# A change to a kernel

A Trainium2 kernel in raw Bass. Each change is traced through the code before it is run; then its result is given, and at the end why.

## The inputs

From the reference program:

~~~python
kernel_name = 'mk_decoder_preln_d1_seqx_r8_3d35d0'
~~~

The reference program's inputs, by name, type and shape:

~~~text
x: float32 [64, 128, 128]
ctx_1024: float32 [64, 120, 128]
mask_Bx1xS2x1_bk0: bool [64, 1, 120, 1]
L0_attn_W_DQ: float32 [128, 32]
L0_attn_W_UQ: float32 [32, 128]
L0_attn_W_QR: float32 [32, 64]
L0_attn_W_DKV: float32 [128, 32]
L0_attn_W_UK: float32 [32, 128]
L0_attn_W_UV: float32 [32, 128]
L0_attn_W_KR: float32 [128, 4]
L0_attn_W_O: float32 [128, 128]
L0_xattn_q1W: float32 [128, 128]
L0_xattn_w1W: float32 [128, 128]
L0_xattn_o1W: float32 [128, 128]
L0_xattn_q2W: float32 [128, 128]
L0_xattn_w2W: float32 [128, 128]
L0_xattn_o2W: float32 [128, 128]
L0_xattn_ffW1: float32 [128, 512]
L0_xattn_ffb1: float32 [512]
L0_xattn_ffW2: float32 [512, 128]
L0_xattn_ffb2: float32 [128]
L0_xattn_g1: float32 [128]
L0_xattn_b1: float32 [128]
L0_xattn_g2: float32 [128]
L0_xattn_b2: float32 [128]
L0_xattn_g3: float32 [128]
L0_xattn_b3: float32 [128]
L0_ffn_router_w: float32 [16, 128]
L0_ffn_router_b: float32 [16]
L0_ffn_expert_w: float32 [16, 128, 128]
~~~

## The kernel

This version passes the check below. Parts that the changes do not touch are left out, as marked.

~~~python
import math
from contextlib import ExitStack
import numpy as np
import concourse.bass as bass
from concourse import mybir
F32 = mybir.dt.float32
F16 = mybir.dt.float16
BF16 = mybir.dt.bfloat16
U8 = mybir.dt.uint8
ALU = mybir.AluOpType
ACT = mybir.ActivationFunctionType
AX = mybir.AxisListType.X
B, S, D = 64, 128, 128
SC = 120
H, DH, DR, DL = 16, 8, 4, 32
FF = 4 * D
E, TOPK = 16, 6
NJ, NG = 4, H // 4
QW = 4
NQ = B // QW
# ... lines 21 to 27 stand in the diff
MQ, MK, MV, MR = 0, H * DH, 2 * H * DH, 3 * H * DH
MEND = MR + H * DR + DR
ROWS_MLA = 2 * (DH + DR)
MLA, SA, CA = 0, 1, 2
LEAD = 16
class Signal:
    def __init__(self, sem, base=0):
        self.sem, self.base = sem, LEAD + base
    def at(self, n):
        return self.base + n
def apart(eng):
    eng.nop(nofuse=True)
def decoder_kernel(nc, a, out):
    ctx = ExitStack()
    with ctx:
        def sb(name, shape, dt=F32):
            return ctx.enter_context(nc.sbuf_tensor(name, shape, dt))
# ... lines 45 to 48 left out
        X = sb("X", [128, B, D])
        Y = sb("Y", [128, B, D])
        T = sb("T", [128, B, 128])
        L = sb("L", [128, B, E])
        id32 = sb("id32", [128, 128])
        id16 = sb("id16", [128, 128], F16)
        idb = sb("idb", [128, 128], BF16)
        cosT = sb("cosT", [128, DR])
        nsin = sb("nsin", [128, DR // 2])
        psin = sb("psin", [128, DR // 2])
# ... lines 59 to 65 stand in the diff
        w_uq = sb("w_uq", [DL, H * DH + H * DR])
        w_ukv = sb("w_ukv", [DL, 2 * H * DH])
        w_mla = sb("w_mla", [128, MEND])
        w_raw = sb("w_raw", [128, 4, D])
        w_x1 = sb("w_x1", [128, 2, D])
        w_x2 = sb("w_x2", [128, 2, D])
        w_o = sb("w_o", [128, 3, D])
# ... lines 73 to 76 left out
        gb = sb("gb", [128, 6, D])
# ... lines 78 to 88 left out
        st6 = sb("st6", [128, 2, 6])
        mv = sb("mv", [128, 2, 2])
        veps = sb("veps", [128, 2])
        rstd = sb("rstd", [128, 2])
        xn = sb("xn", [128, 2, D])
        cx = sb("cx", [SC, 2, D])
        xnT = sb("xnT", [128, 2, 256])
# ... lines 96 to 99 left out
        QK = sb("QK", [128, 2, 3, H, 32], F16)
        QKT = sb("QKT", [128, 2, 3, NG, 128], F16)
        V = sb("V", [128, 2, H, 32])
        negm = sb("negm", [128, 2, NJ, 32], BF16)
        mT = sb("mT", [128, 2, 128], BF16)
        nmr = sb("nmr", [128, 2, SC], BF16)
        P = sb("P", [128, 2, NJ, NG, 128])
        OT = sb("OT", [128, 2, NG * 128])
        rden = sb("rden", [128, 2, H])
        O = sb("O", [128, 2, D])
        OTT = sb("OTT", [128, 2, 128])
        st6c = sb("st6c", [128, 2, 6])
        mvc = sb("mvc", [128, 2, 2])
        vepsc = sb("vepsc", [128, 2])
        rstdc = sb("rstdc", [128, 2])
        r0 = sb("r0", [128, 2, D])
        r1 = sb("r1", [128, 2, D])
        r2 = sb("r2", [128, 2, D])
        SS = ps("SS", [128, NJ, NG, 128])
        B0 = ps("B0", [128, 512])
        B1 = ps("B1", [128, 2, NG, 128], F16)
        B2 = ps("B2", [128, 512])
# ... lines 122 to 127 stand in the diff
        s_init, s_small = sem("init_done"), sem("small_transposed")
        s_wt, s_wtc, s_wf, s_wfc = (sem(n) for n in
                                    ("wd_transposed", "wd_copied", "wf_product", "wf_copied"))
        s_mr, s_prep2, s_prep = sem("mask_terms"), sem("later_weights_ready"), sem("weights_ready")
        per_batch = {
# ... lines 133 to 139 stand in the diff
            "took": (1, 1, 1), "statsc": (0, 1, 1), "aggrc": (0, 1, 1), "vepsc": (0, 1, 1),
            "rstdc": (0, 1, 1), "nrm": (0, 1, 1), "gain": (0, 1, 1), "done": (0, 1, 1)}
        attn_sem = {n: sem(f"attn_{n}") for n in per_batch}
        sems = [{n: Signal(attn_sem[n], B * sum(c[:k])) for n, c in per_batch.items()} for k in range(3)]
        s_ctx = [sem("ctx_loaded0"), sem("ctx_loaded1")]
        NW2 = 4 + 2 + 4 + 6 + 3
        block = ctx.enter_context(nc.Block())
        def pe_step(pe, p, norm, proj, soft, vals, outp):
            q = 1 - p
# ... lines 149 to 154 stand in the diff
                for u in range(2):
                    for g in range(NG):
                        for j in (2 * u, 2 * u + 1):
                            if k == MLA:
                                r = slice(32 * j, 32 * j + ROWS_MLA)
                                pe.matmul(SS[:, j, g, :], QKT[r, p, 1, g, :], QKT[r, p, 0, g, :],
                                          start=True, stop=False)
                                mm = pe.matmul(SS[:, j, g, :], QKT[r, p, 2, g, :], QKT[r, p, 0, g, :],
                                               start=False, stop=True)
                            else:
                                r = slice(32 * j, 32 * j + 32)
                                pe.matmul(SS[0:nk, j, g, :], sel[32 * j:32 * j + NG, g, 0:nk],
                                          mT[32 * j:32 * j + NG, p, :], start=True, stop=False)
# ... lines 168 to 197 stand in the diff
                pe.transpose(B3[:, 0:128], xn[:, q, :], id32[:]).then_inc(m["xnT_ps"].sem, 1)
# ... lines 199 to 221 stand in the diff
                pe.wait_ge(m["xnT"].sem, m["xnT"].at(s + 2))
                pe.wait_ge(m["lo"].sem, m["lo"].at(s + 1))
                if k == MLA:
                    pe.matmul(B0[:, 0:MEND], xnT[:, q, 0:128], w_mla[:], start=True, stop=True
                              ).then_inc(m["proj"].sem, 1)
                elif k == SA:
                    pe.matmul(B0[:, 0:256], xnT[:, q, 0:128], w_x1[:].rearrange("p a n -> p (a n)"),
                              start=True, stop=True).then_inc(m["proj"].sem, 1)
                else:
# ... lines 231 to 251 stand in the diff
                pe.wait_ge(m["lo"].sem, m["lo"].at(s + 2))
                if outp:
                    pe.wait_ge(sems[outp[0]]["took"].sem, sems[outp[0]]["took"].at(outp[1] - 1))
                for t in range(2):
                    n = 128 if t == 0 else nk
                    for g in range(NG):
                        mm = pe.transpose(B1[:, t, g, 0:n],
                                          QK[0:n, q, t, 4 * g:4 * g + 4, :].rearrange("t h r -> t (h r)"),
                                          id16[0:n, 0:n])
                mm.then_inc(m["qkT_ps"].sem, 1)
# ... lines 262 to 282 stand in the diff
                m, nk = sems[k], SC if k == CA else S
                act.wait_ge(m["ST"].sem, m["ST"].at(2 * s + u + 1))
                act.wait_ge(m["PV"].sem, m["PV"].at(s - 1))
                o = P[0:nk, p, 2 * u:2 * u + 2].rearrange("k j g q -> k (j g q)")
                src = SS[0:nk, 2 * u:2 * u + 2].rearrange("k j g q -> k (j g q)")
                if k == CA:
                    apart(act)
                    act.activation(o, src, ACT.Exp, bias=maskbias[:, bass.ds(s, 1)], scale=SCALE_X
                                   ).then_inc(m["exp"].sem, 1)
# ... lines 292 to 319 stand in the diff
                                   B0[:, 0:MV].rearrange("t (a h d) -> t a h d", a=2, d=DH),
                                   ACT.Copy).then_inc(m["hi"].sem, 1)
                    act.activation(V[:, q, :, 0:DH], B0[:, MV:MR].rearrange("t (h d) -> t h d", d=DH),
                                   ACT.Copy).then_inc(m["v"].sem, 1)
                else:
                    qv = B0[:, 0:128].rearrange("t (h o d) -> t h o d", o=1, d=DH).broadcast_to([128, H, 2, DH])
                    act.activation(QK[:, q, 0, :, 0:2 * DH].rearrange("t h (r d) -> t h r d", r=2), qv,
                                   ACT.Copy).then_inc(m["hi"].sem, 1)
                    if k == CA:
                        act.wait_ge(m["lo"].sem, m["lo"].at(s))
# ... lines 330 to 332 left out
                    act.activation(V[0:nk, q, :, 0:DH], B0[0:nk, 128:256].rearrange("t (h d) -> t h d", d=DH),
                                   ACT.Copy).then_inc(m["v"].sem, 1)
                    if k == CA:
                        act.wait_ge(m["kf"].sem, m["kf"].at(s + 2))
                        src = kf[0:nk, q, :]
                    else:
                        src = B0[0:nk, 128:256]
# ... lines 340 to 354 stand in the diff
                m = sems[MLA]
                v.wait_ge(m["exp"].sem, m["exp"].at(2 * s + u + 1))
                for j in (2 * u, 2 * u + 1):
                    ins = v.scalar_tensor_tensor(P[:, p, j], P[:, p, j], P_LO,
# ... lines 359 to 364 stand in the diff
                for u in range(2):
                    v.wait_ge(m["S"].sem, m["S"].at(2 * s + u + 1))
                    v.wait_ge(m["mT_ps"].sem, m["mT_ps"].at(s - 1))
                    v.tensor_reduce(negm[:, p, 2 * u:2 * u + 2, 0:NG], SS[:, 2 * u:2 * u + 2, :, 0:nk],
                                    AX, ALU.max, negate=True).then_inc(m["max"].sem, 1)
            if outp:
                k, s = outp
                m, i = sems[k], s - 2
                v.wait_ge(m["wo"].sem, m["wo"].at(s - 1))
                if k == MLA:
                    v.tensor_tensor(X[:, i, :], B1f[:, 0:128], X[:, i, :], ALU.add).then_inc(m["took"].sem, 1)
                else:
                    v.wait_ge(m["nrm"].sem, m["nrm"].at(s - 3))
# ... lines 378 to 422 stand in the diff
                v.wait_ge(m["hi"].sem, m["hi"].at((1 if k == MLA else 2) * (s + 2)))
                v.wait_ge(m["v"].sem, m["v"].at(s + 2))
                if k == MLA:
                    x = B0[:, MR:MEND].rearrange("t (h d) -> t h d", d=DR)
                    x2 = B0[:, MR:MEND].rearrange("t (h c e) -> t h c e", e=2, c=DR // 2)
                    y2 = rt2[:, q].rearrange("t h (c e) -> t h c e", e=2)
                    n = [128, H + 1, DR // 2]
# ... lines 430 to 432 left out
                    v.tensor_tensor(y2[:, :, :, 1], x2[:, :, :, 0], psin[:].unsqueeze(1).broadcast_to(n),
                                    ALU.mult).then_inc(m["t1"].sem, 1)
# ... lines 435 to 438 left out
                    v.wait_ge(m["lo"].sem, m["lo"].at(s))
                    v.tensor_tensor(rr[:, q], rt1[:, q], rt2[:, q], ALU.add).then_inc(m["rot"].sem, 1)
# ... lines 441 to 444 left out
                    v.tensor_copy(QK[:, q, 1, :, DH:DH + DR], kr).then_inc(m["rhi"].sem, 1)
# ... lines 446 to 448 left out
                    v.tensor_tensor(QK[:, q, 1, :, 2 * DH + DR:ROWS_MLA], kr, QK[:, q, 1, :, DH:DH + DR],
                                    ALU.subtract).then_inc(m["lo"].sem, 1)
                else:
                    ksrc = kf[0:nk, q, :] if k == CA else B0[0:nk, 128:256]
                    bc = lambda z, n: z.rearrange("t (h o d) -> t h o d", o=1, d=DH).broadcast_to([n, H, 2, DH])
                    v.tensor_tensor(QK[:, q, 0, :, 2 * DH:32].rearrange("t h (r d) -> t h r d", r=2),
                                    bc(B0[:, 0:128], 128),
                                    QK[:, q, 0, :, 0:2 * DH].rearrange("t h (r d) -> t h r d", r=2),
                                    ALU.subtract)
# ... lines 458 to 510 stand in the diff
                v.wait_ge(m["rstd"].sem, m["rstd"].at(s + 3))
                v.wait_ge(m["xnT_ps"].sem, m["xnT_ps"].at(s + 1))
                if k == SA:
# ... lines 514 to 524 stand in the diff
                k, s = norm
                m = sems[k]
                if isinstance(s, int):
                    po.wait_ge(sems[SA]["done"].sem, sems[SA]["done"].at(s + 3))
# ... lines 529 to 543 stand in the diff
                po.wait_ge(m["aggrc"].sem, m["aggrc"].at(s - 1))
                po.wait_ge(m["rstdc"].sem, m["rstdc"].at(s - 3))
                apart(po)
                po.tensor_scalar(vepsc[:, p:p + 1], mvc[:, p, 1:2], LN_EPS, None, ALU.add
                                 ).then_inc(m["vepsc"].sem, 1)
                po.wait_ge(m["vepsc"].sem, m["vepsc"].at(s - 1))
# ... lines 550 to 566 stand in the diff
                po.wait_ge(m["xn"].sem, m["xn"].at(s + 3))
                apart(po)
                po.tensor_copy(Y[:, s + 2, :], xn[:, p, :]).then_inc(m["nm"].sem, 1)
            if norm and norm[0] == CA:
                k, s = norm
                m = sems[k]
                po.wait_ge(m["S"].sem, m["S"].at(2 * (s + 1)))
                apart(po)
                po.tensor_copy(nmr[:, p, :], mask_terms[:, s + 2, :]).then_inc(m["nm"].sem, 1)
# ... lines 576 to 601 left out
        NHC = FF // 128
# ... lines 603 to 616 left out
        def mlp_pool_step(po, s, p, runs):
            q = 1 - p
            if runs(1):
                po.wait_ge(f["yT_ps"].sem, f["yT_ps"].at(s))
                po.tensor_copy(yb[:, q], Y[:, bass.ds(QW * (s + 1), QW), :]).then_inc(f["y"].sem, 1)
            if runs(-1):
                for ag, ve, rs in (("ag", "ve", "rs"), ("ag2", "ve2", "rs2")):
                    po.wait_ge(f[ag].sem, f[ag].at(s))
                    apart(po)
                    po.tensor_scalar(ve4[:], mv8[:, :, 1], LN_EPS, None, ALU.add).then_inc(f[ve].sem, 1)
# ... lines 627 to 629 left out
        def mlp_pe_step(pe, s, p, runs):
            q = 1 - p
            if runs(1):
# ... lines 633 to 635 left out
                for b in range(QW):
                    mm = pe.transpose(B0[:, b * 128:(b + 1) * 128], yb[:, q, b, :], id32[:])
                mm.then_inc(f["yT_ps"].sem, 1)
            if runs(-1):
                pe.wait_ge(f["o"].sem, f["o"].at(s))
                pe.wait_ge(f["r"].sem, f["r"].at(s - 1))
                for b in range(QW):
                    mm = pe.transpose(B3[:, b * 128:(b + 1) * 128], oT[:, q, b * 128:(b + 1) * 128], id32[:])
                mm.then_inc(f["b_ps"].sem, 1)
# ... lines 645 to 650 left out
            if runs(-2):
                pe.wait_ge(f["n2"].sem, f["n2"].at(s - 1))
                pe.wait_ge(f["t"].sem, f["t"].at(s - 2))
                for b in range(QW):
                    mm = pe.transpose(B1f[:, b * 128:(b + 1) * 128], t2[:, b, :], id32[:])
                mm.then_inc(f["t_ps"].sem, 1)
            if runs(0):
                pe.wait_ge(f["o"].sem, f["o"].at(s))
                for c in range(NHC):
                    pe.wait_ge(f["h"].sem, f["h"].at(NHC * s + c + 1))
                    mm = pe.matmul(B2[:], w_f2[:, c, :], hT[:, p, c, :], start=(c == 0), stop=(c == NHC - 1))
                mm.then_inc(f["o_ps"].sem, 1)
            if runs(-2):
# ... lines 664 to 668 left out
                for b in range(QW):
                    mm = pe.matmul(B0[:, b * E:(b + 1) * E], tT[:, p, b * 128:(b + 1) * 128], w_r[:],
# ... lines 671 to 768 left out
        def moe_gates(v, s, p):
# ... lines 770 to 794 left out
            v.tensor_scalar(g6[:, :, 1], g6[:, :, 0], MOE_EPS, None, ALU.add).then_inc(e["s6e"].sem, 1)
            v.wait_ge(e["s6e"].sem, e["s6e"].at(s + 1))
            v.reciprocal(g6[:, :, 2], g6[:, :, 1]).then_inc(e["r6"].sem, 1)
            v.wait_ge(e["r6"].sem, e["r6"].at(s + 1))
            v.tensor_tensor(gsel[:], graw[:], bc(g6[:, :, 2]), ALU.mult).then_inc(e["g1"].sem, 1)
            v.wait_ge(e["g1"].sem, e["g1"].at(s + 1))
            v.tensor_reduce(g6[:, :, 3], gsel[:], AX, ALU.add).then_inc(e["ga"].sem, 1)
# ... lines 802 to 805 left out
            v.reciprocal(g6[:, :, 1], g6[:, :, 0]).then_inc(e["gr"].sem, 1)
            v.wait_ge(e["gr"].sem, e["gr"].at(s + 1))
            v.wait_ge(e["sc"].sem, e["sc"].at(QW * (s - 1)))
            v.tensor_tensor(gate[:, p], gsel[:], bc(g6[:, :, 1]), ALU.mult).then_inc(e["gate"].sem, 1)
# ... lines 810 to 842 left out
        def moe_pool_step(po, s, p, runs):
# ... lines 844 to 848 left out
            if runs(0):
                for b in range(QW):
# ... lines 851 to 853 left out
                    po.tensor_tensor(padd[:, b2], sc[:, b2, 0:4], sc[:, b2, 4:8], ALU.add).then_inc(e["p1"].sem, 1)
# ... lines 855 to 859 left out
                    po.tensor_tensor(psum3[:, b2], padd[:, b2, 0], padd[:, b2, 1], ALU.add).then_inc(e["p3"].sem, 1)
        def moe_dve_step(v, s, p, runs):
            if runs(1):
                moe_logits(v, s + 1)
            if runs(0):
                v.wait_ge(e["gate"].sem, e["gate"].at(s + 1))
                for b in range(QW):
# ... lines 867 to 869 left out
                    for x in range(ND):
                        src = bank(b2, x // 4)[:, x % 4 * D:(x % 4 + 1) * D]
# ... lines 872 to 883 left out
                    v.scalar_tensor_tensor(ob[:, b2, :], acc[:, b2, (ND - 1) % 2, :], epsT[:, p, b:b + 1],
                                           psum3[:, b2], ALU.add, ALU.add).then_inc(e["out"].sem, 1)
            elif runs(1):
                moe_gates(v, s + 1, 1 - p)
        def moe_store(sp):
# ... lines 889 to 893 left out
            for b2 in range(2):
                sp.wait_ge(e_st[b2], 16 * (B // 2))
        @block.vector
        def _(v):
            v.memset(QK[:].rearrange("p a t h r -> p (a t h r)").bitcast(F32), 0.0)
            v.memset(V[:], 0.0).then_inc(s_init, 1)
# ... lines 900 to 906 stand in the diff
            v.tensor_copy(id16[:], id32[:])
            v.tensor_copy(idb[:], id32[:])
            v.tensor_copy(sel[:], sel32[:].unsqueeze(2).broadcast_to([128, NG, 128])).then_inc(s_init, 1)
            v.wait_ge(s_wt, 1)
            v.tensor_copy(w_dT[:, 0, :], B0[0:DL, 0:128])
# ... lines 912 to 915 left out
            v.tensor_copy(w_mla[:, MK:MR], B3[:, 0:256]).then_inc(s_prep, 1)
# ... lines 917 to 932 left out
            for k in (SA, CA):
                seam(v, dve_step, k)
                if k == SA:
                    v.wait_ge(sems[MLA]["took"].sem, sems[MLA]["took"].at(B))
                steady(v, dve_step, k)
            seam(v, dve_step, CA + 1)
            v.wait_ge(sems[CA]["done"].sem, sems[CA]["done"].at(B))
# ... lines 940 to 942 left out
        def warm_up(pe, k):
            pe.wait_ge(sems[k]["lo"].sem, sems[k]["lo"].at(3))
# ... lines 945 to 947 left out
        def _(pe):
# ... lines 949 to 951 left out
            pe.transpose(B0[0:DL, 128:256], w_dqkv[:, DL:2 * DL], id32[:]).then_inc(s_wt, 1)
            pe.wait_ge(s_wtc, 1)
            pe.matmul(B2[:, 0:192], w_dT[:, 0, :], w_uq[:], start=True, stop=True)
            pe.matmul(B3[:, 0:256], w_dT[:, 1, :], w_ukv[:], start=True, stop=True).then_inc(s_wf, 1)
# ... lines 956 to 960 left out
            pe.wait_ge(sems[MLA]["lo"].sem, sems[MLA]["lo"].at(B - 1))
            pe.transpose(B0[0:SC, 320:320 + B], mask_f[:], id32[0:B, 0:B])
            pe.transpose(B0[:, 256:256 + E], w_rt[:], id32[0:E, 0:E]).then_inc(s_small, 1)
# ... lines 964 to 969 left out
            pe.wait_ge(sems[CA]["done"].sem, sems[CA]["done"].at(B))
# ... lines 971 to 974 left out
        def _(act):
# ... lines 976 to 979 left out
            for k in (SA, CA):
                seam(act, act_step, k)
                if k == SA:
                    act.activation(mask_terms[:].rearrange("p b t -> p (b t)"),
                                   mask_rows[:].rearrange("p b t -> p (b t)"),
                                   ACT.Copy, scale=MASKED).then_inc(s_mr, 1)
                steady(act, act_step, k)
            seam(act, act_step, CA + 1)
            act.wait_ge(sems[CA]["done"].sem, sems[CA]["done"].at(B))
# ... lines 989 to 992 left out
        def _(po):
# ... lines 994 to 1004 left out
            po.wait_ge(sems[CA]["done"].sem, sems[CA]["done"].at(B))
# ... lines 1006 to 1084 left out
~~~

## The check

Each version is built for the chip and then run in the instruction-level simulator with its race detector on. The run must end, and the outputs must be finite and agree with the reference within bounds. A version can fail by a data race, a semaphore race, a deadlock, NaN or inf, wrong values, a read of memory that it has not written, or a refusal by the build. The simulator fills memory that was never written with NaN and refuses most reads of bytes that still belong to an earlier tile. The race detector takes semaphore waits and drains, with what follows from them, as order. Queue order serves between TensorE's matmuls and transposes, except in the row-tile case below; on another engine it does not order a compute instruction's write after an earlier compute instruction's read, whatever the distance. It also counts as data races, when nothing orders them, two engines on one PSUM bank and 32-partition quadrant, reads included; two matmuls from different row tiles of one tiling mode into one bank and quadrant; and two Pool instructions in which different Q7 cores both read or both write the same 16 partitions, the cores being counted from each operand's start partition. A wait on an engine's compute instruction covers its earlier compute instructions. Most reads of SBUF or PSUM bytes last written under another tensor's name are refused, padding included.

## Change 1, to the kernel above

~~~diff
--- before.py
+++ after.py
@@ -21,7 +21,7 @@
 LN_EPS = 1e-5
 MOE_EPS = 1e-10
 CLIP = 80.0
-MASKED = -1e9
+MASKED = -998244352.0
 SCALE_MLA = 1.0 / math.sqrt(DH + DR)
 SCALE_X = 1.0 / math.sqrt(DH)
 P_LO = math.exp(-CLIP * SCALE_MLA)
@@ -59,7 +59,7 @@
         causal = sb("causal", [128, 128])
         sel32 = sb("sel32", [128, NG])
         sel = sb("sel", [128, NG, 128], BF16)
-        onesb = sb("onesb", [128, 128], BF16)
+        mean = sb("mean", [128, 128], BF16)
         neghalf = sb("neghalf", [128, 4])
         w_dqkv = sb("w_dqkv", [128, 2 * DL])
         w_dT = sb("w_dT", [DL, 2, 128])
@@ -122,6 +122,7 @@
         B3 = ps("B3", [128, 512])
         B1f = B1[:].rearrange("r t g k -> r (t g k)").bitcast(F32)
         B3b = B3[:, 256:320].bitcast(BF16)
+        B3k = B3[:, 128:384].bitcast(F16)
         s_x0, s_x1 = sem("x_first"), sem("x_rest")
         s_c, s_w, s_w2, s_m = (sem(n) for n in
                                ("consts_loaded", "mla_weights_loaded", "weights_loaded", "mask_loaded"))
@@ -133,7 +134,7 @@
             "stats": (1, 1, 0), "aggr": (1, 1, 0), "veps": (1, 1, 0), "rstd": (1, 1, 0), "xn": (1, 1, 1),
             "xnT_ps": (1, 1, 1), "xnT": (1, 1, 1), "proj": (1, 1, 1), "v": (1, 1, 1), "kf": (0, 0, 1),
             "hi": (1, 2, 2), "lo": (1, 1, 1), "t1": (1, 0, 0), "rot": (1, 0, 0), "rhi": (1, 0, 0),
-            "kb": (1, 0, 0), "qkT_ps": (2, 1, 1), "qkT_ps2": (1, 0, 0), "qkT": (1, 1, 1), "nm": (0, 1, 1),
+            "kb": (1, 0, 0), "kbT_ps": (1, 0, 0), "kbT": (1, 0, 0), "qkT_ps": (1, 1, 1), "qkT": (1, 1, 1), "nm": (0, 1, 1),
             "S": (0, 2, 2), "max": (0, 2, 2), "mT_ps": (0, 1, 1), "mT": (0, 1, 1), "ST": (2, 2, 2),
             "exp": (2, 2, 2), "clip": (2, 0, 0), "PV": (1, 1, 1), "OT": (1, 1, 1), "OTt": (1, 1, 1),
             "rden": (1, 1, 1), "O": (1, 1, 1), "O_ps": (1, 1, 1), "OTT": (1, 1, 1), "wo": (1, 1, 1),
@@ -149,6 +150,7 @@
             def score_pass(k, s, m, nk):
                 if k == MLA:
                     pe.wait_ge(m["qkT"].sem, m["qkT"].at(s + 1))
+                    pe.wait_ge(m["kbT"].sem, m["kbT"].at(s + 1))
                     pe.wait_ge(m["exp"].sem, m["exp"].at(2 * s))
                 else:
                     pe.wait_ge(m["mT"].sem, m["mT"].at(s + 1))
@@ -168,30 +170,18 @@
                                 mm = pe.matmul(SS[0:nk, j, g, :], QKT[r, p, 1, g, 0:nk], QKT[r, p, 0, g, :],
                                                start=False, stop=True)
                     mm.then_inc(m["ST"].sem, 1)
-            if soft and soft[0] != MLA:
-                k, s = soft
-                m, nk = sems[k], SC if k == CA else S
-                pe.wait_ge(m["qkT"].sem, m["qkT"].at(s + 1))
-                if k == CA:
-                    pe.wait_ge(m["nm"].sem, m["nm"].at(s + 1))
-                pe.wait_ge(m["exp"].sem, m["exp"].at(2 * s))
-                for u in range(2):
-                    for g in range(NG):
-                        for j in (2 * u, 2 * u + 1):
-                            r = slice(32 * j, 32 * j + 32)
-                            if k == CA:
-                                pe.matmul(SS[:, j, g, 0:nk], onesb[32 * j:32 * j + 1, :],
-                                          nmr[32 * j:32 * j + 1, p, :], start=True, stop=False)
-                            mm = pe.matmul(SS[:, j, g, 0:nk], QKT[r, p, 0, g, :], QKT[r, p, 1, g, 0:nk],
-                                           start=(k != CA), stop=True)
-                    mm.then_inc(m["S"].sem, 1)
-            if soft and soft[0] == MLA:
-                score_pass(*soft, sems[MLA], S)
             if proj:
                 k, s = proj
                 m, nk = sems[k], SC if k == CA else S
                 pe.wait_ge(m["xn"].sem, m["xn"].at(s + 2))
-                pe.wait_ge(m["OTT"].sem, m["OTT"].at(s - 1))
+                pe.wait_ge(m["xnT"].sem, m["xnT"].at(s + 1))
+                if k == MLA:
+                    pe.wait_ge(m["kbT"].sem, m["kbT"].at(s + 1))
+                if k == SA and isinstance(s, int):
+                    pe.wait_ge(sems[MLA]["kbT"].sem, sems[MLA]["kbT"].at(B))
+                if k != MLA:
+                    pe.wait_ge(m["mT"].sem, m["mT"].at(s))
+                pe.wait_ge(m["OTT"].sem, m["OTT"].at(s - 2))
                 if k == CA:
                     pe.wait_ge(s_ctx[q], 8 * (s + 1 - q) + 16)
                     pe.transpose(B3[:, 128:128 + nk], cx[:, q, :], id32[0:nk, 0:nk])
@@ -199,23 +189,35 @@
             if outp:
                 k, s = outp
                 m = sems[k]
-                pe.wait_ge(m["OTT"].sem, m["OTT"].at(s - 1))
-                pe.wait_ge(m["qkT"].sem, m["qkT"].at(s + 1 if proj or soft else B))
-                pe.matmul(B1f[:, 0:128], OTT[:, p, :], w_o[:, k, :], start=True, stop=True
-                          ).then_inc(m["wo"].sem, 1)
-            if vals:
-                k, s = vals
+                pe.wait_ge(m["O"].sem, m["O"].at(s - 1))
+                if not proj:
+                    pe.wait_ge(m["OTT"].sem, m["OTT"].at(s - 2))
+                    pe.wait_ge(m["mT"].sem, m["mT"].at(B if not soft else s))
+                    pe.wait_ge(m["xnT"].sem, m["xnT"].at(B))
+                pe.transpose(B3[:, 384:512], O[:, p, :], id32[:]).then_inc(m["O_ps"].sem, 1)
+            if soft and soft[0] != MLA:
+                k, s = soft
                 m, nk = sems[k], SC if k == CA else S
-                pe.wait_ge(m["v"].sem, m["v"].at(s))
-                pe.wait_ge(m["O"].sem, m["O"].at(s - 1))
+                pe.wait_ge(m["qkT"].sem, m["qkT"].at(s + 1))
+                if k == SA and isinstance(s, int):
+                    pe.wait_ge(sems[MLA]["exp"].sem, sems[MLA]["exp"].at(2 * B))
+                if k == CA:
+                    pe.wait_ge(m["nm"].sem, m["nm"].at(s + 1))
                 for u in range(2):
-                    pe.wait_ge((m["clip"] if k == MLA else m["exp"]).sem, (m["clip"] if k == MLA else m["exp"]).at(2 * s + u - 1))
+                    pe.wait_ge(m["exp"].sem, m["exp"].at(2 * s + u - 1))
+                    if k == CA:
+                        for j in (2 * u, 2 * u + 1):
+                            pe.matmul(SS[:, j, :, 0:nk], mean[:],
+                                      nmr[:, p, :].unsqueeze(1).broadcast_to([128, NG, nk]),
+                                      start=True, stop=False)
                     for g in range(NG):
                         for j in (2 * u, 2 * u + 1):
-                            mm = pe.matmul(B2[32 * j:32 * j + 32, g * 128:(g + 1) * 128],
-                                           V[0:nk, q, 4 * g + j, :], P[0:nk, q, j, g, :],
-                                           start=True, stop=True)
-                mm.then_inc(m["PV"].sem, 1)
+                            r = slice(32 * j, 32 * j + 32)
+                            mm = pe.matmul(SS[:, j, g, 0:nk], QKT[r, p, 0, g, :], QKT[r, p, 1, g, 0:nk],
+                                           start=(k != CA), stop=(k != CA or g == NG - 1))
+                    mm.then_inc(m["S"].sem, 1)
+            if soft and soft[0] == MLA:
+                score_pass(*soft, sems[MLA], S)
             if proj:
                 k, s = proj
                 m, nk = sems[k], SC if k == CA else S
@@ -231,21 +233,36 @@
                     pe.matmul(B0[:, 0:128], xnT[:, q, 0:128], w_x2[:, 0, :], start=True, stop=True)
                     pe.matmul(B0[0:nk, 128:256], xnT[:, q, 128:128 + nk], w_x2[:, 1, :],
                               start=True, stop=True).then_inc(m["proj"].sem, 1)
+            if outp:
+                k, s = outp
+                m = sems[k]
+                pe.wait_ge(m["OTT"].sem, m["OTT"].at(s - 1))
+                if soft:
+                    pe.wait_ge(sems[soft[0]]["qkT"].sem, sems[soft[0]]["qkT"].at(soft[1] + 1))
+                pe.matmul(B1f[:, 0:128], OTT[:, p, :], w_o[:, k, :], start=True, stop=True
+                          ).then_inc(m["wo"].sem, 1)
+            if vals:
+                k, s = vals
+                m, nk = sems[k], SC if k == CA else S
+                done = m["clip"] if k == MLA else m["exp"]
+                pe.wait_ge(m["v"].sem, m["v"].at(s))
+                pe.wait_ge(m["O"].sem, m["O"].at(s - 1))
+                for u in range(2):
+                    pe.wait_ge(done.sem, done.at(2 * s + u - 1))
+                    for g in range(NG):
+                        for j in (2 * u, 2 * u + 1):
+                            mm = pe.matmul(B2[32 * j:32 * j + 32, g * 128:(g + 1) * 128],
+                                           V[0:nk, q, 4 * g + j, :], P[0:nk, q, j, g, :],
+                                           start=True, stop=True)
+                mm.then_inc(m["PV"].sem, 1)
             if soft and soft[0] != MLA:
                 k, s = soft
                 m = sems[k]
                 pe.wait_ge(m["max"].sem, m["max"].at(2 * s + 2))
-                pe.wait_ge(m["xnT"].sem, m["xnT"].at(s + 2 if proj else B))
+                pe.wait_ge(m["xnT"].sem, m["xnT"].at(s + 2 if proj and proj[0] == k else B))
+                if outp:
+                    pe.wait_ge(sems[outp[0]]["OTT"].sem, sems[outp[0]]["OTT"].at(outp[1] - 1))
                 pe.transpose(B3b, negm[:, p].rearrange("t j r -> t (j r)"), idb[:]).then_inc(m["mT_ps"].sem, 1)
-            if vals:
-                k, s = vals
-                m = sems[k]
-                pe.wait_ge(m["OT"].sem, m["OT"].at(s))
-                for g in range(NG):
-                    mm = pe.transpose(B2[:, g * 128:(g + 1) * 128], OT[:, q, g * 128:(g + 1) * 128], id32[:])
-                mm.then_inc(m["OTt"].sem, 1)
-            if soft and soft[0] != MLA:
-                score_pass(*soft, sems[soft[0]], SC if soft[0] == CA else S)
             if proj:
                 k, s = proj
                 m, nk = sems[k], SC if k == CA else S
@@ -262,21 +279,22 @@
             if vals:
                 k, s = vals
                 m = sems[k]
-                pe.wait_ge(m["O"].sem, m["O"].at(s))
-                if soft and soft[0] != MLA:
-                    pe.wait_ge(sems[soft[0]]["mT"].sem, sems[soft[0]]["mT"].at(soft[1] + 1))
-                elif proj:
-                    pe.wait_ge(sems[proj[0]]["xnT"].sem, sems[proj[0]]["xnT"].at(proj[1] + 2))
-                pe.transpose(B3[:, 0:128], O[:, q, :], id32[:]).then_inc(m["O_ps"].sem, 1)
+                pe.wait_ge(m["OT"].sem, m["OT"].at(s))
+                for g in range(NG):
+                    mm = pe.transpose(B2[:, g * 128:(g + 1) * 128], OT[:, q, g * 128:(g + 1) * 128], id32[:])
+                mm.then_inc(m["OTt"].sem, 1)
+            if soft and soft[0] != MLA:
+                score_pass(*soft, sems[soft[0]], SC if soft[0] == CA else S)
             if proj and proj[0] == MLA:
                 k, s = proj
                 m = sems[k]
-                pe.wait_ge(m["qkT_ps2"].sem, m["qkT_ps2"].at(s + 2))
                 pe.wait_ge(m["kb"].sem, m["kb"].at(s + 2))
+                if outp:
+                    pe.wait_ge(m["OTT"].sem, m["OTT"].at(s - 1))
                 for g in range(NG):
-                    mm = pe.transpose(B1[:, 0, g, :],
+                    mm = pe.transpose(B3k[:, g * 128:(g + 1) * 128],
                                       QK[:, q, 2, 4 * g:4 * g + 4, :].rearrange("t h r -> t (h r)"), id16[:])
-                mm.then_inc(m["qkT_ps"].sem, 1)
+                mm.then_inc(m["kbT_ps"].sem, 1)
         def act_step(act, p, norm, proj, soft, vals, outp):
             q = 1 - p
             def exps(k, s, u):
@@ -292,28 +310,31 @@
                 else:
                     act.activation(o, src, ACT.Exp, scale=SCALE_MLA if k == MLA else SCALE_X
                                    ).then_inc(m["exp"].sem, 1)
-            if soft and soft[0] == MLA:
-                exps(*soft, 0)
             if proj:
                 k, s = proj
                 m, nk = sems[k], SC if k == CA else S
                 act.wait_ge(m["xnT_ps"].sem, m["xnT_ps"].at(s + 2))
+                if outp:
+                    act.wait_ge(sems[outp[0]]["O_ps"].sem, sems[outp[0]]["O_ps"].at(outp[1] - 1))
                 act.wait_ge(m["proj"].sem, m["proj"].at(s))
                 n = 128 + nk if k == CA else 128
                 act.activation(xnT[:, q, 0:n], B3[:, 0:n], ACT.Copy).then_inc(m["xnT"].sem, 1)
+            if outp:
+                k, s = outp
+                m = sems[k]
+                act.wait_ge(m["O_ps"].sem, m["O_ps"].at(s - 1))
+                act.wait_ge(m["wo"].sem, m["wo"].at(s - 3))
+                act.activation(OTT[:, p, :], B3[:, 384:512], ACT.Copy).then_inc(m["OTT"].sem, 1)
             if soft and soft[0] == MLA:
-                exps(*soft, 1)
-            if vals:
-                k, s = vals
-                m = sems[k]
-                act.wait_ge(m["PV"].sem, m["PV"].at(s))
-                act.wait_ge(m["OTt"].sem, m["OTt"].at(s - 2))
-                act.activation(OT[:, q, :], B2[:], ACT.Copy).then_inc(m["OT"].sem, 1)
+                for u in range(2):
+                    exps(*soft, u)
             if proj:
                 k, s = proj
                 m, nk = sems[k], SC if k == CA else S
                 act.wait_ge(m["proj"].sem, m["proj"].at(s + 2))
-                act.wait_ge(m["qkT_ps"].sem, m["qkT_ps"].at(2 * s if k == MLA else s))
+                act.wait_ge(m["qkT_ps"].sem, m["qkT_ps"].at(s))
+                if k == MLA:
+                    act.wait_ge(m["kb"].sem, m["kb"].at(s))
                 act.wait_ge(m["PV"].sem, m["PV"].at(s))
                 if k == MLA:
                     act.activation(QK[:, q, 0:2, :, 0:DH],
@@ -340,15 +361,29 @@
                     act.activation(QK[0:nk, q, 1].rearrange("t h (r z d) -> t h r z d", r=2, z=2)[:, :, :, 0, :],
                                    src.rearrange("t (h o d) -> t h o d", o=1, d=DH).broadcast_to([nk, H, 2, DH]),
                                    ACT.Copy).then_inc(m["hi"].sem, 1)
+            if vals:
+                k, s = vals
+                m = sems[k]
+                act.wait_ge(m["PV"].sem, m["PV"].at(s))
+                act.wait_ge(m["OTt"].sem, m["OTt"].at(s - 2))
+                act.activation(OT[:, q, :], B2[:], ACT.Copy).then_inc(m["OT"].sem, 1)
+            if proj and proj[0] == MLA:
+                k, s = proj
+                m = sems[k]
+                act.wait_ge(m["lo"].sem, m["lo"].at(s + 2))
+                act.wait_ge(m["kbT_ps"].sem, m["kbT_ps"].at(s))
+                h = DH + DR
+                act.activation(QK[:, q, 2, :, 0:h], QK[:, q, 1, :, h:2 * h], ACT.Copy)
+                act.activation(QK[:, q, 2, :, h:2 * h], QK[:, q, 1, :, 0:h], ACT.Copy).then_inc(m["kb"].sem, 1)
             if soft and soft[0] != MLA:
                 for u in range(2):
                     exps(*soft, u)
-            if vals:
-                k, s = vals
-                m = sems[k]
-                act.wait_ge(m["O_ps"].sem, m["O_ps"].at(s))
-                act.wait_ge(m["wo"].sem, m["wo"].at(s - 2))
-                act.activation(OTT[:, q, :], B3[:, 0:128], ACT.Copy).then_inc(m["OTT"].sem, 1)
+            if proj and proj[0] == MLA:
+                k, s = proj
+                m = sems[k]
+                act.wait_ge(m["kbT_ps"].sem, m["kbT_ps"].at(s + 2))
+                act.wait_ge(m["ST"].sem, m["ST"].at(2 * s))
+                act.activation(QKT[:, q, 2].rearrange("r g k -> r (g k)"), B3k, ACT.Copy).then_inc(m["kbT"].sem, 1)
         def dve_step(v, p, norm, proj, soft, vals, outp):
             q = 1 - p
             def clip(s, u):
@@ -359,6 +394,23 @@
                                                  causal[:].unsqueeze(1).broadcast_to([128, NG, 128]),
                                                  ALU.max, ALU.min)
                 ins.then_inc(m["clip"].sem, 1)
+            if norm and norm[0] != CA:
+                k, s = norm
+                m = sems[k]
+                if k == SA and isinstance(s, int):
+                    v.wait_ge(sems[MLA]["took"].sem, sems[MLA]["took"].at(s + 3))
+                v.wait_ge(m["aggr"].sem, m["aggr"].at(s + 1))
+                apart(v)
+                v.bn_stats(st6[:, p, :], X[:, s + 2, :]).then_inc(m["stats"].sem, 1)
+            if norm and norm[0] != CA:
+                k, s = norm
+                m = sems[k]
+                v.wait_ge(m["stats"].sem, m["stats"].at(s + 3))
+                v.wait_ge(m["xn"].sem, m["xn"].at(s + 1))
+                apart(v)
+                v.bn_aggr(mv[:, p, :], st6[:, p, :]).then_inc(m["aggr"].sem, 1)
+            if soft and soft[0] == MLA:
+                clip(soft[1], 0)
             if soft and soft[0] != MLA:
                 k, s = soft
                 m, nk = sems[k], SC if k == CA else S
@@ -378,45 +430,6 @@
                     if k == SA:
                         v.wait_ge(m["nm"].sem, m["nm"].at(s - 1))
                     v.tensor_tensor(r0[:, p, :], B1f[:, 0:128], Y[:, i, :], ALU.add).then_inc(m["took"].sem, 1)
-            if soft and soft[0] == MLA:
-                clip(soft[1], 0)
-                clip(soft[1], 1)
-            if soft and soft[0] != MLA:
-                k, s = soft
-                m = sems[k]
-                v.wait_ge(m["mT_ps"].sem, m["mT_ps"].at(s + 1))
-                v.wait_ge(m["ST"].sem, m["ST"].at(2 * s - 2))
-                v.tensor_copy(mT[:, p, :], B3b).then_inc(m["mT"].sem, 1)
-            if outp and outp[0] != MLA:
-                k, s = outp
-                m = sems[k]
-                v.wait_ge(m["took"].sem, m["took"].at(s - 1))
-                v.wait_ge(m["aggrc"].sem, m["aggrc"].at(s - 3))
-                apart(v)
-                v.bn_stats(st6c[:, p, :], r0[:, p, :]).then_inc(m["statsc"].sem, 1)
-            if vals:
-                k, s = vals
-                m = sems[k]
-                v.wait_ge(m["OTt"].sem, m["OTt"].at(s))
-                v.wait_ge(m["O"].sem, m["O"].at(s - 2))
-                ot = B2[:].rearrange("t (h r) -> t h r", r=32)
-                v.reciprocal(rden[:, q, :], ot[:, :, DH]).then_inc(m["rden"].sem, 1)
-            if outp and outp[0] != MLA:
-                k, s = outp
-                m = sems[k]
-                v.wait_ge(m["statsc"].sem, m["statsc"].at(s - 1))
-                v.wait_ge(m["nrm"].sem, m["nrm"].at(s - 3))
-                apart(v)
-                v.bn_aggr(mvc[:, p, :], st6c[:, p, :]).then_inc(m["aggrc"].sem, 1)
-            if vals:
-                k, s = vals
-                m = sems[k]
-                v.wait_ge(m["rden"].sem, m["rden"].at(s))
-                v.wait_ge(m["O_ps"].sem, m["O_ps"].at(s - 2))
-                o = (O[:, q, :].rearrange("t (h d) -> t h d", d=DH) if k == MLA
-                     else O[:, q, :].rearrange("t (d h) -> t h d", d=DH))
-                v.tensor_tensor(o, ot[:, :, 0:DH], rden[:, q, :].unsqueeze(2).broadcast_to([128, H, DH]),
-                                ALU.mult).then_inc(m["O"].sem, 1)
             if proj:
                 k, s = proj
                 m, nk = sems[k], SC if k == CA else S
@@ -458,53 +471,32 @@
                     kv = QK[0:nk, q, 1].rearrange("t h (r z d) -> t h r z d", r=2, z=2)
                     v.tensor_tensor(kv[:, :, :, 1, :], bc(ksrc, nk), kv[:, :, :, 0, :],
                                     ALU.subtract).then_inc(m["lo"].sem, 1)
-            if outp and outp[0] != MLA:
-                k, s = outp
-                m = sems[k]
-                v.wait_ge(m["rstdc"].sem, m["rstdc"].at(s - 1))
-                v.wait_ge(m["gain"].sem, m["gain"].at(s - 3))
-                v.tensor_scalar(r1[:, p, :], r0[:, p, :], mvc[:, p, 0:1], rstdc[:, p:p + 1],
-                                ALU.subtract, ALU.mult).then_inc(m["nrm"].sem, 1)
-            if norm and norm[0] != CA:
-                k, s = norm
-                m = sems[k]
-                if k == SA and isinstance(s, int):
-                    v.wait_ge(sems[MLA]["took"].sem, sems[MLA]["took"].at(s + 3))
-                v.wait_ge(m["aggr"].sem, m["aggr"].at(s + 1))
-                apart(v)
-                v.bn_stats(st6[:, p, :], X[:, s + 2, :]).then_inc(m["stats"].sem, 1)
-            if outp and outp[0] != MLA:
-                k, s = outp
-                m = sems[k]
-                v.wait_ge(m["nrm"].sem, m["nrm"].at(s - 1))
-                v.wait_ge(m["done"].sem, m["done"].at(s - 3))
-                v.tensor_tensor(r2[:, p, :], r1[:, p, :], gb[:, 2 * (k - 1), :], ALU.mult
-                                ).then_inc(m["gain"].sem, 1)
-            if norm and norm[0] != CA:
-                k, s = norm
-                m = sems[k]
-                v.wait_ge(m["stats"].sem, m["stats"].at(s + 3))
-                v.wait_ge(m["xn"].sem, m["xn"].at(s + 1))
-                apart(v)
-                v.bn_aggr(mv[:, p, :], st6[:, p, :]).then_inc(m["aggr"].sem, 1)
-            if outp and outp[0] != MLA:
-                k, s = outp
-                m = sems[k]
-                v.wait_ge(m["gain"].sem, m["gain"].at(s - 1))
-                v.tensor_tensor(Y[:, s - 2, :], r2[:, p, :], gb[:, 2 * (k - 1) + 1, :], ALU.add
-                                ).then_inc(m["done"].sem, 1)
+            if soft and soft[0] == MLA:
+                clip(soft[1], 1)
+            if soft and soft[0] != MLA:
+                k, s = soft
+                m = sems[k]
+                v.wait_ge(m["mT_ps"].sem, m["mT_ps"].at(s + 1))
+                v.wait_ge(m["ST"].sem, m["ST"].at(2 * s - 2))
+                v.tensor_copy(mT[:, p, :], B3b).then_inc(m["mT"].sem, 1)
             if proj:
                 k, s = proj
                 m, nk = sems[k], SC if k == CA else S
-                v.wait_ge(m["qkT_ps"].sem, m["qkT_ps"].at(2 * s + 3 if k == MLA else s + 2))
+                v.wait_ge(m["qkT_ps"].sem, m["qkT_ps"].at(s + 2))
                 v.wait_ge(m["ST"].sem, m["ST"].at(2 * s))
-                dst = QKT[:, q].rearrange("r t g k -> r (t g k)")
-                src = B1[:].rearrange("r t g k -> r (t g k)")
                 if k == CA:
                     v.tensor_copy(QKT[:, q, 0].rearrange("r g k -> r (g k)"), B1[:, 0].rearrange("r g k -> r (g k)"))
                     v.tensor_copy(QKT[:, q, 1, :, 0:nk], B1[:, 1, :, 0:nk]).then_inc(m["qkT"].sem, 1)
                 else:
-                    v.tensor_copy(dst[:, 0:1024], src).then_inc((m["qkT_ps2"] if k == MLA else m["qkT"]).sem, 1)
+                    v.tensor_copy(QKT[:, q, 0:2].rearrange("r t g k -> r (t g k)"),
+                                  B1[:].rearrange("r t g k -> r (t g k)")).then_inc(m["qkT"].sem, 1)
+            if outp and outp[0] != MLA:
+                k, s = outp
+                m = sems[k]
+                v.wait_ge(m["took"].sem, m["took"].at(s - 1))
+                v.wait_ge(m["aggrc"].sem, m["aggrc"].at(s - 3))
+                apart(v)
+                v.bn_stats(st6c[:, p, :], r0[:, p, :]).then_inc(m["statsc"].sem, 1)
             if norm and norm[0] != CA:
                 k, s = norm
                 m = sems[k]
@@ -514,11 +506,49 @@
                     v.wait_ge(m["nm"].sem, m["nm"].at(s + 1))
                 v.tensor_scalar(xn[:, p, :], X[:, s + 2, :], mv[:, p, 0:1], rstd[:, p:p + 1],
                                 ALU.subtract, ALU.mult).then_inc(m["xn"].sem, 1)
-            if proj and proj[0] == MLA:
-                k, s = proj
-                m = sems[k]
-                v.wait_ge(m["qkT_ps"].sem, m["qkT_ps"].at(2 * s + 4))
-                v.tensor_copy(dst[:, 1024:1536], src[:, 0:512]).then_inc(m["qkT"].sem, 1)
+            if outp and outp[0] != MLA:
+                k, s = outp
+                m = sems[k]
+                v.wait_ge(m["statsc"].sem, m["statsc"].at(s - 1))
+                v.wait_ge(m["nrm"].sem, m["nrm"].at(s - 3))
+                apart(v)
+                v.bn_aggr(mvc[:, p, :], st6c[:, p, :]).then_inc(m["aggrc"].sem, 1)
+            if vals:
+                k, s = vals
+                m = sems[k]
+                v.wait_ge(m["OTt"].sem, m["OTt"].at(s))
+                v.wait_ge(m["O"].sem, m["O"].at(s - 2))
+                ot = B2[:].rearrange("t (h r) -> t h r", r=32)
+                v.reciprocal(rden[:, q, :], ot[:, :, DH]).then_inc(m["rden"].sem, 1)
+            if vals:
+                k, s = vals
+                m = sems[k]
+                v.wait_ge(m["rden"].sem, m["rden"].at(s))
+                v.wait_ge(m["O_ps"].sem, m["O_ps"].at(s - 2))
+                o = (O[:, q, :].rearrange("t (h d) -> t h d", d=DH) if k == MLA
+                     else O[:, q, :].rearrange("t (d h) -> t h d", d=DH))
+                v.tensor_tensor(o, ot[:, :, 0:DH], rden[:, q, :].unsqueeze(2).broadcast_to([128, H, DH]),
+                                ALU.mult).then_inc(m["O"].sem, 1)
+            if outp and outp[0] != MLA:
+                k, s = outp
+                m = sems[k]
+                v.wait_ge(m["rstdc"].sem, m["rstdc"].at(s - 1))
+                v.wait_ge(m["gain"].sem, m["gain"].at(s - 3))
+                v.tensor_scalar(r1[:, p, :], r0[:, p, :], mvc[:, p, 0:1], rstdc[:, p:p + 1],
+                                ALU.subtract, ALU.mult).then_inc(m["nrm"].sem, 1)
+            if outp and outp[0] != MLA:
+                k, s = outp
+                m = sems[k]
+                v.wait_ge(m["nrm"].sem, m["nrm"].at(s - 1))
+                v.wait_ge(m["done"].sem, m["done"].at(s - 3))
+                v.tensor_tensor(r2[:, p, :], r1[:, p, :], gb[:, 2 * (k - 1), :], ALU.mult
+                                ).then_inc(m["gain"].sem, 1)
+            if outp and outp[0] != MLA:
+                k, s = outp
+                m = sems[k]
+                v.wait_ge(m["gain"].sem, m["gain"].at(s - 1))
+                v.tensor_tensor(Y[:, s - 2, :], r2[:, p, :], gb[:, 2 * (k - 1) + 1, :], ALU.add
+                                ).then_inc(m["done"].sem, 1)
         def pool_step(po, p, norm, proj, soft, vals, outp):
             q = 1 - p
             if norm and norm[0] == CA:
@@ -529,15 +559,17 @@
                 po.wait_ge(m["xnT_ps"].sem, m["xnT_ps"].at(s + 1))
                 apart(po)
                 po.tensor_copy(xn[:, p, :], Y[:, s + 2, :]).then_inc(m["xn"].sem, 1)
-            if proj and proj[0] == MLA:
-                k, s = proj
-                m = sems[k]
-                po.wait_ge(m["lo"].sem, m["lo"].at(s + 2))
-                po.wait_ge(m["qkT_ps"].sem, m["qkT_ps"].at(2 * s))
-                h = DH + DR
+            if norm and norm[0] != CA:
+                k, s = norm
+                m = sems[k]
+                po.wait_ge(m["aggr"].sem, m["aggr"].at(s + 3))
+                po.wait_ge(m["rstd"].sem, m["rstd"].at(s + 1))
                 apart(po)
-                po.tensor_copy(QK[:, q, 2, :, 0:h], QK[:, q, 1, :, h:2 * h])
-                po.tensor_copy(QK[:, q, 2, :, h:2 * h], QK[:, q, 1, :, 0:h]).then_inc(m["kb"].sem, 1)
+                po.tensor_scalar(veps[:, p:p + 1], mv[:, p, 1:2], LN_EPS, None, ALU.add).then_inc(m["veps"].sem, 1)
+                po.wait_ge(m["veps"].sem, m["veps"].at(s + 3))
+                po.wait_ge(m["xn"].sem, m["xn"].at(s + 1))
+                po.tensor_tensor(rstd[:, p:p + 1], veps[:, p:p + 1], neghalf[:, 1:2], ALU.pow
+                                 ).then_inc(m["rstd"].sem, 1)
             if outp and outp[0] != MLA:
                 k, s = outp
                 m = sems[k]
@@ -550,17 +582,6 @@
                 po.wait_ge(m["nrm"].sem, m["nrm"].at(s - 3))
                 po.tensor_tensor(rstdc[:, p:p + 1], vepsc[:, p:p + 1], neghalf[:, 1:2], ALU.pow
                                  ).then_inc(m["rstdc"].sem, 1)
-            if norm and norm[0] != CA:
-                k, s = norm
-                m = sems[k]
-                po.wait_ge(m["aggr"].sem, m["aggr"].at(s + 3))
-                po.wait_ge(m["rstd"].sem, m["rstd"].at(s + 1))
-                apart(po)
-                po.tensor_scalar(veps[:, p:p + 1], mv[:, p, 1:2], LN_EPS, None, ALU.add).then_inc(m["veps"].sem, 1)
-                po.wait_ge(m["veps"].sem, m["veps"].at(s + 3))
-                po.wait_ge(m["xn"].sem, m["xn"].at(s + 1))
-                po.tensor_tensor(rstd[:, p:p + 1], veps[:, p:p + 1], neghalf[:, 1:2], ALU.pow
-                                 ).then_inc(m["rstd"].sem, 1)
             if norm and norm[0] == SA:
                 k, s = norm
                 m = sems[k]
@@ -900,7 +921,7 @@
             v.wait_ge(s_init, 1)
             v.memset(V[:, :, :, DH:DH + 1], 1.0)
             v.memset(negm[:], 0.0)
-            v.memset(onesb[:], 1.0)
+            v.memset(mean[:], 1.0 / 128)
             v.memset(neghalf[:], -0.5)
             v.memset(p18[:], -1.0)
             v.wait_ge(s_c, 16 * 6)
~~~

### Trace

1. Hunks in order.
 - MASKED becomes -998244352.
 - `onesb` becomes `mean` [128,128] BF16, same size.
 - `B3k` is a new F16 view of B3 columns 128:384.
 - Semaphores: `qkT_ps2` goes, `kbT_ps` and `kbT` come, and `qkT_ps` counts 1 per MLA batch.
 - `score_pass` gains a kbT wait.
 - PE: xn transpose first; O transpose moves to `outp`, into B3[:,384:512]; S pass uses `mean`; `wo` and PV move; kb transposes go to B3k.
 - ACT: OTT moves to `outp`; OT comes after hi; ACT now makes QK slot 2 and copies B3k to QKT slot 2.
 - DVE: stats and aggr come first, clips are split, the tail is reordered, and qkT copies slots 0:2.
 - Pool: kb copies go; veps and rstd precede vepsc.
 - The memset becomes 1/128.

2. Indices. In a step s, proj handles item s+1 (slot q), soft s (p), vals s-1 (q), outp s-2 (p). Thus `O[:, p, :]` in outp names the slot that vals filled a step earlier. With B=64 even, the seam keeps the parities, assuming seam steps overlap old s=B-2..B+1 with new s=-2..1 (the helper lines are left out).

3. B3 is one 2 KiB bank, in `pe_step` with five PE writers and with ACT and DVE readers. Can a PE write meet a read?
 - MLA step s=10: the xn transpose waits xnT at 11 and kbT at 11, the previous step's last ACT read of B3, and OTT at 8, also the previous step's. The O transpose follows at once. ACT's xnT copy waits `xnT_ps` at 12 and, under `if outp`, `O_ps` at 9, so it cannot start while O is being transposed. OTT follows on ACT. The kb transposes wait kb at 12 and OTT at 9; kb lies after xnT on ACT, so both reads are done. ACT copies B3k after `kbT_ps` at 12.
 - SA or CA step: negm's transpose waits xnT and OTT of the step; DVE's mT copy waits mT_ps; the next xn transpose waits mT at s, all earlier items. ACT reads nothing of B3 until that PE write, so ACT and DVE do not meet.

4. Seams for B3.
 - (SA,-1) with soft (MLA,63): MLA kbT at 64 is waited on, and xnT SA at(0) equals MLA's 64.
 - (CA,-1) with soft (SA,63): the condition `proj[0] == k` is false, so negm waits only xnT SA at 64, while ACT may be reading CA's item 0. Is that a conflict? Earlier in the same step PE has executed `pe.wait_ge(m["xnT"].sem, m["xnT"].at(s + 2))` for CA before its proj matmul, and the OTT wait at 62 also lies behind that read on ACT. Covered twice.
 - No proj, CA step 63: the O transpose waits OTT at 61, mT at 63, xnT at 64. Step 64 waits mT at 64. Both hold.

5. B1 is shared by the QK transposes and `wo`. `wo` waits soft's qkT at s+1, DVE's copy in the previous step, later on DVE than that step's took. The QK transposes wait lo at s+2 and took at s-1. Without soft, at CA step 64, OTT at 63 depends on O at 63, which DVE issues after the earlier took. Ordered.

6. QK slot 2 on ACT. Reads of QK[:,q,1]: the DH parts are ACT's own hi, the rest DVE's. `act.wait_ge(m["lo"].sem, m["lo"].at(s + 2))` covers both, since lo waited on hi. Overwriting slot 2 waits kbT_ps at s. The next hi over QK[:,q,0:2] is a write after ACT's own kb read: the MLA branch waits kb at s; for SA at s=-1 that wait is absent, but ACT has already waited kbT_ps at s+2 in the earlier step, and PE's transposes followed kb. Closed. Both kb copies precede the increment, and a wait covers the earlier one.

7. QKT. ACT writes slot 2 after ST at 2s, so item s-1 is scored; DVE writes 0:2 after the same count. `score_pass` waits both qkT and kbT at s+1. The third slot therefore arrives from B3k with the same g,k order.

8. S pass into SS. For item s, half u, the previous exp of that half is number 2(s-1)+u+1 = 2s+u-1, exactly the wait. SA at s=0 waits all 128 MLA exps. DVE's earlier maxima are behind the exps through mT and ST.

9. The CA mask. `mean[:]` against nmr broadcast to [128,4,120]: 480 columns, one bank j. Start clears bank j, sets the 480 columns, and the four QKT matmuls with start=False add to them. Since the clear happens once before all four groups, no later start wipes a partial sum; the Trainium skill's PSUM page asks exactly for that single first_mm per bank and quadrant. Stop sits on g=3; that page says last_mm has no effect. Is the 128-row matmul against a 32-row tile in one bank a row-tile race? The rule stated is two row tiles of one tiling mode; these are different modes, and each bank j sees only row tile j. This is the least certain point, since a full-array matmul is not plainly in that rule.
   Values: 998244352 = 119·2^23, exact in BF16, and 128 partial sums of 119·2^16 are exact in fp32. nmr is copied over all 128 partitions from mask_terms, which ACT writes over all of them. Whether mask_rows is equal over partitions is in left-out lines; its finite content is certain from the old full read.

10. Deadlock. MLA step: PE xn, O, scores (previous step's qkT, kbT), proj (ACT xnT), wo (OTT), PV (previous clips), QK (lo, took), OTt (OT), kb. ACT: xnT, OTT, exps, hi (proj, PV), OT, kb (lo), kbT. DVE: stats, aggr, clip0, took, lo, clip1, qkT, xn, O. Each wait points backward. In SA, mT_ps needs max, xnT and OTT only; DVE's took and lo before mT need wo, hi and PV, all issued by PE earlier than negm. Pool gives rstd before waiting aggrc, which DVE issues after xn; that order matches.

11. Counts. kb, kbT_ps and kbT are (1,0,0), one increment per item each; qkT_ps is one per item, awaited at s+2 and s. V, P and B2 keep their waits: hi waits PV at s, exps PV at s-1, PV O at s-1. DVE stats of SA waits MLA took at s+3. The s_init line of memsets is a rename, and `mean` is filled before CA.

12. Forecast: no fault follows from the printed lines. The riskiest new access is the O transpose into the bank ACT reads for xnT; the O_ps wait in ACT's xnT copy closes it. The residual doubt is the mixed-tile accumulation in step 9.

Verdict before the run: it passes the check (chance of passing: 77 in 100).

### Result

The version passed the check.

## Why change 1 passed

A near version failed with a data race:

~~~text
PsumBankConflict: PSUM bank conflict (core 0): Activation READ(B3) and the earlier PE WRITE(B3) both use PSUM bank 7, partitions 0-31, and nothing orders them: the earlier instruction is PE instruction #135 and engine Activation is only synchronized with PE instructions through #134.
Prior Instruction I-2913 :  PE Matmult wait:S[attn_O]>=R[PE_tmp_2910] out=[dt.float32@B3_set+384:[[512, 128], [1, 128]]] in=[dt.float32@id32_set:[[128, 128], [1, 128]], dt.float32@O_set:[[256, 128], [1, 128]]] start_tensor_calc=True stop_tensor_calc=True is_transpose=True tile_size=(128, 128) tile_position=(0, 0)  update:S[attn_O_ps]++1
[cut]
~~~

From that version to this one (the hunks that bear on the fault; 3 others are left out):

~~~diff
--- before.py
+++ after.py
@@ -315,4 +315,6 @@
                 m, nk = sems[k], SC if k == CA else S
                 act.wait_ge(m["xnT_ps"].sem, m["xnT_ps"].at(s + 2))
+                if outp:
+                    act.wait_ge(sems[outp[0]]["O_ps"].sem, sems[outp[0]]["O_ps"].at(outp[1] - 1))
                 act.wait_ge(m["proj"].sem, m["proj"].at(s))
                 n = 128 + nk if k == CA else 128
~~~

The easiest place to break was B3, PSUM bank 7. The change moves the O transpose within it, to `pe.transpose(B3[:, 384:512], O[:, p, :], id32[:])`, directly after the xn transpose into columns 0:128. ACT's copy `act.activation(xnT[:, q, 0:n], B3[:, 0:n], ACT.Copy)` reads other columns, but the same bank and all quadrants. The check counts two engines on one bank and quadrant as a race unless they are ordered, and the PSUM page says a collision goes by bank and quadrant, not by address.

The near version lacked the wait under `if outp:` on `O_ps` at `outp[1] - 1`. Its xnT copy waited only for `xnT_ps` and `proj`. The message names an Activation read of B3 against PE #135, I-2913, writing B3+384 and incrementing `attn_O_ps`, with ACT synchronized only through #134. The read is likely the xnT copy, and #134 likely the xn transpose.

With the added wait, at s=10 ACT needs `xnT_ps` at 12 and `O_ps` at 9, so both writes are complete. In the other direction, the next xn transpose waits `xnT` at s+1, `kbT` at s+1 in MLA, and `OTT` at s-2, the preceding step's ACT reads.

The trace in hindsight. The forecast was right. Step 3 decided it: it named the `if outp` wait, and step 12 named the same access as the riskiest. Step 10 is false in "need wo, hi and PV, all issued by PE": `hi` is incremented by ACT, after it has waited on PE's `proj` and `PV`; the absence of a cycle still follows, because both are issued before negm's transpose. Step 11 is false in calling the memset line "a rename": the value written changes too, from 1.0 to 1/128, as step 1 says. Step 9 left open whether a full-array matmul and a 32-row tile in one bank count as a race; the checker did not report one, and a run on a chip is not run. Step 9 also rested on left-out lines for equal mask rows, and step 2 on the left-out seam helper; the pass shows the results stay within the bounds.

To carry over. When a transpose is moved next to another into the same PSUM bank and quadrants, check that each reader on another engine is ordered after the last PE write issued there that does not itself wait for that reader, not only after the write of the columns it reads.
